# A change to a kernel

A Trainium2 kernel in raw Bass. Each change is traced through the code before it is run; then its result is given, and at the end why.

## The inputs

From the reference program:

~~~python
kernel_name = 'mk_macaron_d2_jaxref_r8_26ffb4'
~~~

The reference program's inputs, by name, type and shape:

~~~text
L0_attn_hidden_states: float32 [16, 256, 128]
L0_attn_attention_mask: int32 [4, 512]
L0_attn_Wq: float32 [128, 128]
L0_attn_bq: float32 [128]
L0_attn_Wqa: float32 [128, 128]
L0_attn_bqa: float32 [128]
L0_attn_Wk: float32 [128, 128]
L0_attn_bk: float32 [128]
L0_attn_Wka: float32 [128, 128]
L0_attn_bka: float32 [128]
L0_attn_Wv: float32 [128, 128]
L0_attn_bv: float32 [128]
L0_attn_gamma: float32 [128]
L0_attn_beta: float32 [128]
L0_ffn_gate_w: float32 [16, 128]
L0_ffn_w_gate_up: float32 [16, 128, 128]
L0_ffn_w_down: float32 [16, 64, 128]
L0_ffn_shared_w_gate: float32 [352, 128]
L0_ffn_shared_w_up: float32 [352, 128]
L0_ffn_shared_w_down: float32 [128, 352]
L0_ffn_shared_gate_w: float32 [1, 128]
L1_attn_Wq: float32 [128, 128]
L1_attn_bq: float32 [128]
L1_attn_Wk: float32 [128, 128]
L1_attn_bk: float32 [128]
L1_ffn_Wr1: float32 [64, 128]
L1_ffn_br1: float32 [64]
L1_ffn_Wr2: float32 [8, 64]
L1_ffn_br2: float32 [8]
L1_ffn_W1: float32 [8, 512, 128]
L1_ffn_b1: float32 [8, 512]
L1_ffn_W2: float32 [8, 128, 512]
L1_ffn_b2: float32 [8, 128]
~~~

## The kernel

This version passes the check below. Parts that the changes do not touch are left out, as marked.

~~~python
from contextlib import ExitStack
import concourse.bass as bass
from concourse import mybir
ALU = mybir.AluOpType
ACT = mybir.ActivationFunctionType
F32 = mybir.dt.float32
F32R = mybir.dt.float32r
AX_X = mybir.AxisListType.X
P = 128
D = 128
TILES = 4
GTOK = TILES * P
SEQ = 256
GROUPS = 8
E0, F0 = 16, 64
PAIRS = E0 // 2
SHARED = 352
SH_ROWS = [128, 128, 96]
N0 = PAIRS + len(SH_ROWS)
E1, H1 = 8, 512
CH1 = H1 // P
N1 = E1 * CH1
RING = 4
LO = 32
HI_BY_ACT = (1, 3)
EPS = 1e-5
BIG = 1.0e30
INV = float(D) ** -0.5
C_G, C_H, C_D = 0, E0 * F0, 2 * E0 * F0
C_SG = C_D + PAIRS * D
C_SU, C_SD = C_SG + SHARED, C_SG + 2 * SHARED
W0_COLS = C_SD + len(SH_ROWS) * D
W1_COLS = E1 * H1
W0_PARTS = 4
W0_PART = W0_COLS // W0_PARTS
SMALL = [
    ("ident", P), ("gate0", E0 + 1), ("tie", TILES * E0),
    ("wr1", 64), ("wr2", E1), ("b1", N1), ("b2", E1), ("br1", 1), ("gamma", 1), ("beta", 1),
    ("bq", 1), ("bk", 1), ("wq", D), ("wqa", D), ("wk", D), ("wka", D), ("wv", D), ("bq_row", D), ("bqa_row", D),
    ("bka_row", D), ("bv_row", D), ("ones_row", P), ("wq1", D), ("wk1", D), ("bq1", 1), ("bk1", 1), ("tri0", SEQ),
    ("tri1", P),
]
FIRST_SMALL = P + E0 + 1 + TILES * E0
SMALL_AT = {}
SMALL_COLS = 0
for _n, _w in SMALL:
    SMALL_AT[_n] = (SMALL_COLS, _w)
    SMALL_COLS += _w
def program(nc, x_in, small_in, sel_in, w0_in, w1_in, w2_in, out):
    x_dram = x_in.rearrange("a (b p) d -> p (a b) d", p=P)
    out_dram = out.rearrange("a (b p) d -> p (a b) d", p=P)
    with ExitStack() as ctx:
        def sb(name, shape, dt=F32):
            return ctx.enter_context(nc.sbuf_tensor(name, shape, dt))
        def sem(name):
            return ctx.enter_context(nc.semaphore(name))
        X = sb("x_sb", [P, GROUPS * TILES, D])
        small = sb("small_sb", [P, SMALL_COLS])
        def split_weights(name, cols):
            high = sb(name + "_high", [P, cols], F32R)
            with nc.sbuf_tensor(name + "_raw", [P, cols], F32) as raw:
                pass
            return high, sb(name + "_low", [P, cols], F32R), raw
        w0h, w0l, w0raw = split_weights("w0", W0_COLS)
        w1h, w1l, w1raw = split_weights("w1", W1_COLS)
        w2h, w2l, w2raw = split_weights("w2", W1_COLS)
        work = sb("work", [P, 2, RING, GTOK])
        with nc.sbuf_tensor("attn", [P, 2, RING, GTOK], F32) as attn:
            pass
        hi = sb("hi", [P, RING, GTOK], F32R)
        lo = sb("lo", [P, RING, GTOK], F32R)
        with nc.sbuf_tensor("sel_raw", [64, PAIRS + 1 + E1, P], F32) as sel_raw:
            pass
        sel = sb("sel", [64, PAIRS + 1 + E1, P], F32R)
        xn = sb("xn", [P, 2, TILES, D])
        xT = sb("xT", [P, 2, GTOK])
        xh, xl = sb("xh", [P, 2, GTOK], F32R), sb("xl", [P, 2, GTOK], F32R)
        combT = sb("combT", [64, 2, GTOK], F32R)
        comb_bc = sb("comb_bc", [P, 2, GTOK])
        term = sb("term", [P, 2, GTOK])
        yT = sb("yT", [P, GTOK])
        hr = sb("hr", [65, GTOK])
        st = sb("st", [P, 2, TILES, 6])
        mv = sb("mv", [P, 2, TILES, 2])
        ve = sb("ve", [P, 2, TILES])
        rstd = sb("rstd", [P, 2, TILES])
        mhalf = sb("mhalf", [P, TILES])
        cm = sb("cm", [P, TILES, P], F32R)
        hold = sb("hold", [P, 1])
        rt = sb("rt", [P, 8, TILES * (E0 + 1)])
        mx = sb("mx", [P, 8, TILES])
        rsum = sb("rsum", [P, 2, TILES])
        rinv = sb("rinv", [P, 2, TILES])
        bank = [ctx.enter_context(nc.psum_tensor(f"bank{i}", [P, GTOK], F32)) for i in range(8)]
        GATE, UP = bank[0:2], bank[2:4]
        RINGB = [bank[0], bank[1], bank[2], bank[7]]
        YB = [bank[3], bank[4]]
        Y0, CB, TB, RB = bank[4], bank[5], bank[6], bank[6]
        CB2 = [bank[5], bank[7]]
        def cst(name, rows=P):
            a, w = SMALL_AT[name]
            return small[0:rows, a:a + w]
        ident = cst("ident")
        s_small, s_small2, s_sel_raw = sem("s_first_small_loaded"), sem("s_small_loaded"), sem("s_sel_loaded")
        s_x0, s_x1 = sem("s_first_x_loaded"), sem("s_x_loaded")
        s_raw = [sem(f"s_w0_raw{n}_loaded") for n in range(W0_PARTS)]
        s_raw1, s_raw2 = sem("s_w1_loaded"), sem("s_w2_loaded")
        s_w12h, s_w12l = sem("s_w12_high"), sem("s_w12_low")
        s_wh, s_wl = sem("s_weights_high"), sem("s_weights_low")
        s_mhalf, s_sel, s_hr1 = sem("s_minus_half"), sem("s_selectors"), sem("s_hr_ones")
        s_out = sem("s_out")
        s_ve, s_rstd, s_xn = sem("s_var_eps"), sem("s_rstd"), sem("s_xn")
        s_T, s_xh, s_xl = sem("s_xn_transposed"), sem("s_xT_high"), sem("s_xT_low")
        s_ct = sem("s_comb_transposed_copied")
        s_yT, s_xo = sem("s_yT"), sem("s_x_updated_by_ffn")
        s_oT = sem("s_out_transposed")
        r0 = {n: sem("s0_" + n) for n in ("chain", "logits", "d", "exp", "comb", "combT")}
        s_up, s_silu, s_t, s_u, s_uh, s_ul, s_dn = (sem("s0_" + n) for n in ("up", "silu", "gated", "scaled", "high", "low", "down"))
        s_gate, s_cb = sem("s0_gate"), sem("s0_comb_bc")
        r1 = {n: sem("s1_" + n) for n in ("chain", "hid", "gelu", "logits", "d", "exp", "comb", "combT")}
        s1_up, s1_he, s1_hiA, s1_hiD, s1_lo, s1_Y = (sem("s1_" + n) for n in ("up", "gelu_f", "high_act", "high_dve", "low", "down"))
        s1_cbp, s1_cb, s1_term, s1_acc = (sem("s1_" + n) for n in ("comb_bc_psum", "comb_bc", "term", "acc"))
        ROUTE, WIDTH = (r0, r1), (E0 + 1, E1)
        A0N = ("chain", "ve1", "rstd1", "ve2", "rstd2", "xn", "T", "hT", "q", "k", "qt", "v", "qT", "kT", "l1", "d1",
               "vc", "e1", "wq", "pool", "mixed", "l2", "mixt", "mtok", "d2", "e2", "w2", "pk", "x")
        a0 = {n: sem("a0_" + n) for n in A0N}
        A1N = ("chain", "ve1", "rstd1", "xn", "T", "xT", "q", "k", "qT", "kT", "s", "nmax", "e", "a", "aT", "aTc", "o", "x")
        a1 = {n: sem("a1_" + n) for n in A1N}
        block = ctx.enter_context(nc.Block())
        def tile_of(g, j):
            return X[:, bass.ds(g * TILES + j, 1), :]
        def group_of(g):
            return X[:, bass.ts(g, TILES), :]
        def t4(ap):
            return ap.rearrange("p (j d) -> p j d", j=TILES)
        def over(col, n):
            return col.unsqueeze(2).broadcast_to([P, TILES, n])
        def down_w(w, k):
            if k < PAIRS:
                return w[:, C_D + k * D:C_D + (k + 1) * D]
            s = k - PAIRS
            return w[0:SH_ROWS[s], C_SD + s * D:C_SD + (s + 1) * D]
        def up_w(w, k, gate):
            if k < PAIRS:
                a = (C_G if gate else C_H) + k * P
                return w[:, a:a + P]
            s = k - PAIRS
            a = (C_SG if gate else C_SU) + s * P
            return w[:, a:a + SH_ROWS[s]]
        def rows(k):
            return P if k < PAIRS else SH_ROWS[k - PAIRS]
        class Chain:
            def __init__(self, eng, s, base):
                self.eng, self.s, self.base, self.n = eng, s, base, 0
            def mark(self, ins):
                self.n += 1
                ins.then_inc(self.s, 1)
            def need(self):
                self.eng.wait_ge(self.s, self.base + self.n)
        def ffn_groups(eng, f, kind, occ, front, back, finish, fronted=False, then=None):
            def after(m, r, g, p):
                return (kind, m + 1, r + 1, g + 1, 1 - p)
            if not fronted:
                front(8 * f, 8 * occ, 0, 0)
            back(8 * f, 8 * occ, 0, 0, after(8 * f, 8 * occ, 0, 0))
            with eng.Fori(0, GROUPS // 2 - 1) as i:
                for p in (1, 0):
                    g = i * 2 + (2 - p)
                    back(g + 8 * f, g + 8 * occ, g, p, after(g + 8 * f, g + 8 * occ, g, p))
            last = (8 * f + GROUPS - 1, 8 * occ + GROUPS - 1, GROUPS - 1)
            back(*last, (GROUPS - 1) % 2, then)
            finish(*last)
        THEN_FFN1 = (1, 2 * GROUPS, 0, 0, 0)
        def slot0(p, k):
            q = p * N0 + k
            return q % RING if q < 16 else (q - 16) % 3
        def soon0(p, k):
            return (p * N0 + k) % (2 * N0) in (0, 1, 2, 19, 20, 21)
        @block.sync
        def _(sp):
            sp.dma_start(X[:, 0:TILES, :], x_dram[:, 0:TILES, :]).then_inc(s_x0, 16)
            sp.dma_start(small[:, 0:FIRST_SMALL], small_in[:, 0:FIRST_SMALL]).then_inc(s_small, 16)
            sp.dma_start(sel_raw[:], sel_in).then_inc(s_sel_raw, 16)
            for n in range(W0_PARTS):
                part = slice(n * W0_PART, (n + 1) * W0_PART)
                sp.dma_start(w0raw[:, part], w0_in[:, part]).then_inc(s_raw[n], 16)
            sp.dma_start(X[:, TILES:, :], x_dram[:, TILES:, :]).then_inc(s_x1, 16)
            sp.dma_start(small[:, FIRST_SMALL:], small_in[:, FIRST_SMALL:]).then_inc(s_small2, 16)
            sp.dma_start(w1raw[:], w1_in).then_inc(s_raw1, 16)
            sp.dma_start(w2raw[:], w2_in).then_inc(s_raw2, 16)
            with sp.Fori(0, GROUPS) as g:
                sp.wait_ge(s_xo, g + 3 * GROUPS + 2)
                sp.dma_start(out_dram[:, bass.ts(g, TILES), :], group_of(g)).then_inc(s_out, 16)
            sp.wait_ge(s_out, 16 * GROUPS)
        @block.gpsimd
        def _(pool):
            nc.gpsimd.memset(mhalf[:], -0.5).then_inc(s_mhalf, 1)
            pool.wait_ge(s_mhalf, 1)
            def power(s_in, s_done, n, p):
                pool.wait_ge(s_in, n + 1)
                nc.gpsimd.tensor_tensor(rstd[:, p, :], ve[:, p, :], mhalf[:], ALU.pow).then_inc(s_done, 1)
            def ffn0(m, r, g, p, nxt):
                for k in range(N0):
                    if k == 0 and nxt:
                        power(s_ve, s_rstd, m + 1, 1 - p)
                    M, n = rows(k), slot0(p, k)
                    pool.wait_ge(s_uh, r * N0 + k + 1)
                    nc.gpsimd.tensor_tensor(lo[0:M, n, :], work[0:M, 1, n, :], hi[0:M, n, :].bitcast(F32), ALU.subtract).then_inc(s_ul, 1)
            def ffn1(m, r, g, p, nxt):
                for e in range(E1):
                    if e == 1 and nxt:
                        power(s_ve, s_rstd, m + 1, 1 - p)
                    if e:
                        pool.wait_ge(s1_term, r * E1 + e + 1)
                        if e > 1:
                            pool.wait_ge(s1_acc, r * (E1 - 1) + e - 1)
                        nc.gpsimd.tensor_tensor(yT[:], yT[:], term[:, e % 2, :], ALU.add).then_inc(s1_acc, 1)
            def front(m, r, g, p):
                power(s_ve, s_rstd, m, p)
            none = lambda *a: None
            QUARTER = W1_COLS // (GROUPS // 2)
            def attn(names, s, split):
                with pool.Fori(0, GROUPS // 2) as i:
                    for a, b in names:
                        for p in (0, 1):
                            power(s[a], s[b], i * 2 + p, p)
                    if split:
                        for n, (wl, raw, wh) in enumerate(((w1l, w1raw, w1h), (w2l, w2raw, w2h))):
                            pool.wait_ge(s_w12h, i * 2 + n + 1)
                            part = bass.ts(i, QUARTER)
                            nc.gpsimd.tensor_tensor(wl[:, part], raw[:, part], wh[:, part].bitcast(F32),
                                                    ALU.subtract).then_inc(s_w12l, 1)
            ffn_groups(pool, 0, 0, 0, front, ffn0, none)
            attn([("ve1", "rstd1"), ("ve2", "rstd2")], a0, True)
            ffn_groups(pool, 1, 0, 1, front, ffn0, none, then=THEN_FFN1)
            ffn_groups(pool, 2, 1, 0, front, ffn1, none, fronted=True)
            attn([("ve1", "rstd1")], a1, False)
            ffn_groups(pool, 3, 1, 1, front, ffn1, none)
        @block.scalar
        def _(act):
            A = nc.scalar.activation
            act.wait_ge(s_sel_raw, 16)
            A(sel[:], sel_raw[:], ACT.Copy).then_inc(s_sel, 1)
            for n in range(W0_PARTS):
                part = slice(n * W0_PART, (n + 1) * W0_PART)
                act.wait_ge(s_raw[n], 16)
                A(w0h[:, part], w0raw[:, part], ACT.Copy).then_inc(s_wh, 1)
            act.wait_ge(s_small2, 16)
            def take_xT(m, p):
                act.wait_ge(s_T, m + 1)
                A(xT[:, p, :], TB[:], ACT.Copy)
                A(xh[:, p, :], TB[:], ACT.Copy).then_inc(s_xh, 1)
            def route_exp(s, r, width):
                act.wait_ge(s["d"], r + 1)
                A(rt[:, 1, 0:TILES * width], rt[:, 0, 0:TILES * width], ACT.Exp).then_inc(s["exp"], 1)
            def take_comb(s, r, m, p):
                act.wait_ge(s["combT"], r + 1)
                A(combT[:, p, :], RB[0:64, :], ACT.Copy).then_inc(s_ct, 1)
            def hidden(r):
                act.wait_ge(r1["hid"], r + 1)
                A(hr[0:64, :], RB[0:64, :], ACT.Gelu, bias=cst("br1", 64)).then_inc(r1["gelu"], 1)
            def front0(m, r, g, p):
                take_xT(m, p)
                route_exp(r0, r, E0 + 1)
                take_comb(r0, r, m, p)
            def take_y(r):
                act.wait_ge(s_dn, r * N0)
                A(yT[:], Y0[:], ACT.Copy).then_inc(s_yT, 1)
            def back0(m, r, g, p, nxt):
                def high(k):
                    M, n = rows(k), slot0(p, k)
                    act.wait_ge(s_u, r * N0 + k + 1)
                    if soon0(p, k) and not (isinstance(g, int) and g == 0 and k < 3):
                        act.wait_ge(s_dn, r * N0 + k - 2)
                    A(hi[0:M, n, :], work[0:M, 1, n, :], ACT.Copy).then_inc(s_uh, 1)
                kind, mn, rn, gn, pn = nxt or (None,) * 5
                for k in range(N0):
                    M = rows(k)
                    act.wait_ge(s_gate, r * N0 + k + 1)
                    A(work[0:M, 0, slot0(p, k), :], GATE[(p + k) % 2][0:M, :], ACT.Silu).then_inc(s_silu, 1)
                    if k == 1 and not (isinstance(g, int) and g == 0):
                        take_y(r)
                    if k:
                        high(k - 1)
                    if nxt and k == 4:
                        take_xT(mn, pn)
                    if kind == 1 and k == 6:
                        hidden(rn)
                    if nxt and k == 7:
                        route_exp(ROUTE[kind], rn, WIDTH[kind])
                    if nxt and k == 10:
                        take_comb(ROUTE[kind], rn, mn, pn)
                high(N0 - 1)
            def finish0(m, r, g):
                take_y(r + 1)
            def front1(m, r, g, p):
                take_xT(m, p)
                hidden(r)
                route_exp(r1, r, E1)
                take_comb(r1, r, m, p)
            def back1(m, r, g, p, nxt):
                for kk in range(N1):
                    e, c = divmod(kk, CH1)
                    act.wait_ge(s1_up, r * N1 + kk + 1)
                    b = small[:, SMALL_AT["b1"][0] + kk:SMALL_AT["b1"][0] + kk + 1]
                    A(work[:, 0, kk % RING, :], RINGB[kk % RING][:], ACT.Gelu, bias=b).then_inc(s1_he, 1)
                    if c in HI_BY_ACT:
                        A(hi[:, kk % RING, :], RINGB[kk % RING][:], ACT.Gelu, bias=b).then_inc(s1_hiA, 1)
                    if c == 1:
                        act.wait_ge(s1_cbp, r * E1 + e + 1)
                        A(comb_bc[:, e % 2, :], CB[:], ACT.Copy).then_inc(s1_cb, 1)
                    if nxt and kk == 11:
                        take_xT(m + 1, 1 - p)
                    if nxt and kk == 16:
                        hidden(r + 1)
                    if nxt and kk == 22:
                        route_exp(r1, r + 1, E1)
                    if nxt and kk == 30:
                        take_comb(r1, r + 1, m + 1, 1 - p)
            none = lambda *a: None
            def attn0():
                def softmax_exp(n, d, e, p):
                    act.wait_ge(a0[d], n + 1)
                    for j in range(TILES):
                        cols = slice(j * D, (j + 1) * D)
                        ins = A(work[:, p, 1, cols], bank[p][:, cols], ACT.Exp, bias=mx[:, p, j:j + 1], scale=INV,
                                accum_out=rsum[:, p, j:j + 1])
                    ins.then_inc(a0[e], 1)
                QUARTER = W1_COLS // (GROUPS // 2)
                act.wait_ge(s_raw1, 16)
                act.wait_ge(s_raw2, 16)
                with act.Fori(0, GROUPS // 2) as i:
                    for p in (0, 1):
                        act.wait_ge(a0["T"], i * 2 + p + 1)
                        A(xT[:, p, :], bank[6 + p][:], ACT.Identity, bias=cst("beta"), scale=cst("gamma"))\
                            .then_inc(a0["hT"], 1)
                    for p in (0, 1):
                        act.wait_ge(a0["q"], i * 2 + p + 1)
                        A(attn[:, 0, p, :], bank[p][:], ACT.Identity, bias=cst("bq")).then_inc(a0["qT"], 1)
                        act.wait_ge(a0["k"], i * 2 + p + 1)
                        A(attn[:, 0, 2 + p, :], bank[2 + p][:], ACT.Identity, bias=cst("bk")).then_inc(a0["kT"], 1)
                        act.wait_ge(a0["v"], i * 2 + p + 1)
                        A(comb_bc[:, p, :], bank[6 + p][:], ACT.Copy).then_inc(a0["vc"], 1)
                    for p in (0, 1):
                        softmax_exp(i * 2 + p, "d1", "e1", p)
                    for wh, raw in ((w1h, w1raw), (w2h, w2raw)):
                        part = bass.ts(i, QUARTER)
                        A(wh[:, part], raw[:, part], ACT.Copy).then_inc(s_w12h, 1)
                    for p in (0, 1):
                        softmax_exp(i * 2 + p, "d2", "e2", p)
            def attn1():
                with act.Fori(0, GROUPS // 2) as i:
                    for p in (0, 1):
                        act.wait_ge(a1["T"], i * 2 + p + 1)
                        A(xT[:, p, :], bank[6 + p][:], ACT.Copy).then_inc(a1["xT"], 1)
                    for p in (0, 1):
                        act.wait_ge(a1["q"], i * 2 + p + 1)
                        A(attn[:, 0, p, :], bank[p][:], ACT.Identity, bias=cst("bq1")).then_inc(a1["qT"], 1)
                        act.wait_ge(a1["k"], i * 2 + p + 1)
                        A(attn[:, 0, 2 + p, :], bank[2 + p][:], ACT.Identity, bias=cst("bk1")).then_inc(a1["kT"], 1)
                    for p in (0, 1):
                        act.wait_ge(a1["nmax"], i * 2 + p + 1)
                        for j in range(TILES):
                            cols = slice((j % 2) * SEQ, (j % 2 + 1) * SEQ)
                            ins = A(work[:, p, j // 2, cols], bank[4 * (j // 2) + p][:, cols], ACT.Exp,
                                    bias=mx[:, p, j:j + 1], scale=INV, accum_out=rsum[:, p, j:j + 1])
                        ins.then_inc(a1["e"], 1)
                    for p in (0, 1):
                        act.wait_ge(a1["aT"], i * 2 + p + 1)
                        A(attn[:, 1, 2 * p, :], bank[2 + p][:], ACT.Copy)
                        A(attn[:, 1, 2 * p + 1, :], bank[6 + p][:], ACT.Copy).then_inc(a1["aTc"], 1)
            act.wait_ge(s_hr1, 1)
            ffn_groups(act, 0, 0, 0, front0, back0, finish0)
            attn0()
            ffn_groups(act, 1, 0, 1, front0, back0, finish0, then=THEN_FFN1)
            ffn_groups(act, 2, 1, 0, front1, back1, none, fronted=True)
            attn1()
            ffn_groups(act, 3, 1, 1, front1, back1, none)
        @block.tensor
        def _(pe):
            MM = nc.tensor.matmul
            def three(dst, w_hi, w_lo, x_hi, x_lo, start, stop):
                MM(dst, w_hi, x_hi, start=start, stop=False)
                MM(dst, w_hi, x_lo, start=False, stop=False)
                return MM(dst, w_lo, x_hi, start=False, stop=stop)
            def transpose4(dst, src, n=P):
                for j in range(TILES):
                    last = nc.tensor.transpose(dst[0:n, j * P:(j + 1) * P], src(j), ident)
                return last
            def is_first(g):
                return isinstance(g, int) and g == 0
            def front_T(m, p):
                pe.wait_ge(s_xn, m + 1)
                transpose4(TB, lambda j: xn[:, p, j, :]).then_inc(s_T, 1)
            def logits0(m, r, p):
                pe.wait_ge(s_xl, m + 1)
                for j in range(TILES):
                    last = MM(RB[:, j * 32:j * 32 + E0 + 1], xT[:, p, j * P:(j + 1) * P], cst("gate0"),
                              start=True, stop=True)
                last.then_inc(r0["logits"], 1)
            def comb_T(s, r):
                pe.wait_ge(s["comb"], r + 1)
                transpose4(RB, lambda j: cm[:, j, :].bitcast(F32)).then_inc(s["combT"], 1)
            def out_T(s, count):
                pe.wait_ge(s, count)
                transpose4(TB, lambda j: yT[:, j * P:(j + 1) * P]).then_inc(s_oT, 1)
            def hidden(m, r, p):
                pe.wait_ge(s_xl, m + 1)
                MM(RB[0:64, :], cst("wr1"), xT[:, p, :], start=True, stop=True).then_inc(r1["hid"], 1)
            def logits1(r):
                pe.wait_ge(r1["gelu"], r + 1)
                for j in range(TILES):
                    last = MM(RB[:, j * 32:j * 32 + E1], hr[0:65, j * P:(j + 1) * P], cst("wr2", 65),
                              start=True, stop=True)
                last.then_inc(r1["logits"], 1)
            def front0(m, r, g, p):
                front_T(m, p)
                logits0(m, r, p)
                comb_T(r0, r)
            def up0(m, r, p, k):
                if k >= N0:
                    return up0(m + 1, r + 1, 1 - p, k - N0)
                M = rows(k)
                if k == 0:
                    pe.wait_ge(s_xl, m + 1)
                if k >= 2 or not is_first(r):
                    pe.wait_ge(s_silu, r * N0 + k - 1)
                three(GATE[(p + k) % 2][0:M, :], up_w(w0h, k, True), up_w(w0l, k, True), xh[:, p, :], xl[:, p, :],
                      True, True).then_inc(s_gate, 1)
                if k >= 2 or not is_first(r):
                    pe.wait_ge(s_t, r * N0 + k - 1)
                three(UP[(p + k) % 2][0:M, :], up_w(w0h, k, False), up_w(w0l, k, False), xh[:, p, :], xl[:, p, :],
                      True, True).then_inc(s_up, 1)
            def spread0(m, r, p, k):
                if k >= N0:
                    return spread0(m + 1, r + 1, 1 - p, k - N0)
                if k > PAIRS:
                    return
                if k == 0:
                    pe.wait_ge(s_ct, m + 1)
                if k >= 2:
                    pe.wait_ge(s_u, r * N0 + k - 1)
                elif not is_first(r):
                    pe.wait_ge(s_u, (r - 1) * N0 + PAIRS if k == 0 else r * N0)
                MM(CB2[(p + k) % 2][:], sel[:, k, :], combT[:, p, :], start=True, stop=True).then_inc(s_cb, 1)
            def down0(r, p, k):
                M, n = rows(k), slot0(p, k)
                if k == 0 and not is_first(r):
                    pe.wait_ge(s_yT, r)
                pe.wait_ge(s_ul, r * N0 + k + 1)
                three(Y0[:], down_w(w0h, k), down_w(w0l, k), hi[0:M, n, :], lo[0:M, n, :],
                      k == 0, k == N0 - 1).then_inc(s_dn, 1)
            def back0(m, r, g, p, nxt):
                kind, mn, rn, gn, pn = nxt or (None,) * 5
                last = N0 if kind == 0 else 0
                if is_first(g):
                    up0(m, r, p, 0)
                    up0(m, r, p, 1)
                    spread0(m, r, p, 0)
                for k in range(N0):
# ... lines 461 to 475 left out
                    if nxt and k == 4:
                        logits0(mn, rn, pn) if kind == 0 else hidden(mn, rn, pn)
                    if kind == 1 and k == 5:
                        logits1(rn)
                    if nxt and k == 9:
                        comb_T(ROUTE[kind], rn)
            def finish0(m, r, g):
                down0(r, g % 2, N0 - 1)
                out_T(s_yT, r + 1)
            def front1(m, r, g, p):
                front_T(m, p)
                hidden(m, r, p)
                logits1(r)
                comb_T(r1, r)
            def up1(m, r, p, kk):
                if kk >= N1:
                    return up1(m + 1, r + 1, 1 - p, kk - N1)
                if kk == 0:
                    pe.wait_ge(s_xl, m + 1)
                ws = slice(kk * P, (kk + 1) * P)
                three(RINGB[kk % RING][:], w1h[:, ws], w1l[:, ws], xh[:, p, :], xl[:, p, :], True, True).then_inc(s1_up, 1)
            def back1(m, r, g, p, nxt):
                def down(kk):
                    e, c = divmod(kk, CH1)
                    first = is_first(r)
                    if c == 0:
                        if e >= 1 or not first:
                            pe.wait_ge(s1_cb, r * E1 + e)
                        if e >= 2 or not first:
                            pe.wait_ge(s1_term, r * E1 + e - 1)
                        MM(CB[:], sel[:, PAIRS + 1 + e, :], combT[:, p, :], start=True, stop=True).then_inc(s1_cbp, 1)
                    ws = slice(kk * P, (kk + 1) * P)
                    pe.wait_ge(s1_lo, r * N1 + kk + 1)
                    last = three(YB[e % 2][:], w2h[:, ws], w2l[:, ws], hi[:, kk % RING, :], lo[:, kk % RING, :],
                                 c == 0, c == CH1 - 1)
                    if c == CH1 - 1:
                        last.then_inc(s1_Y, 1)
                if is_first(g):
                    for kk in range(RING - 1):
                        up1(m, r, p, kk)
                for kk in range(N1):
                    if kk + RING - 1 < N1 or nxt:
                        up1(m, r, p, kk + RING - 1)
                    if kk == 0:
                        pe.wait_ge(s_ct, m + 1)
                    down(kk)
                    if kk == 1 and not is_first(g):
                        out_T(s1_acc, r * (E1 - 1))
                    if nxt and kk == 8:
                        pe.wait_ge(s_xo, m + 1)
                        front_T(m + 1, 1 - p)
                    if nxt and kk == 12:
                        hidden(m + 1, r + 1, 1 - p)
                    if nxt and kk == 15:
                        logits1(r + 1)
                    if nxt and kk == 26:
                        comb_T(r1, r + 1)
            def finish1(m, r, g):
                out_T(s1_acc, (r + 1) * (E1 - 1))
            def tok_major(dst, src, w, bias=None):
                if bias:
                    row = cst(bias, 1).unsqueeze(1).broadcast_to([1, TILES, D])
                    MM(dst[:], cst("ones_row", 1), row, start=True, stop=False)
                for j in range(TILES):
                    last = MM(dst[:, j * D:(j + 1) * D], src[:, j * P:(j + 1) * P], w, start=not bias,
                              stop=(not bias or j == TILES - 1))
                return last
            def attn0():
                tri0, tri1 = cst("tri0"), cst("tri1")
                with pe.Fori(0, GROUPS // 2) as i:
# ... lines 546 to 548 left out
                    for p in (0, 1):
                        pe.wait_ge(a0["hT"], i * 2 + p + 1)
                        MM(bank[p][:], cst("wq"), xT[:, p, :], start=True, stop=True).then_inc(a0["q"], 1)
                        MM(bank[2 + p][:], cst("wk"), xT[:, p, :], start=True, stop=True).then_inc(a0["k"], 1)
                        tok_major(bank[6 + p], xT[:, p, :], cst("wv"), "bv_row").then_inc(a0["v"], 1)
                        tok_major(bank[4 + p], xT[:, p, :], cst("wq"), "bq_row").then_inc(a0["qt"], 1)
                        pe.wait_ge(a0["qT"], i * 2 + p + 1)
                        tok_major(bank[p], attn[:, 0, p, :], cst("wqa"), "bqa_row").then_inc(a0["l1"], 1)
                    for p in (0, 1):
                        pe.wait_ge(a0["wq"], i * 2 + p + 1)
                        pe.wait_ge(a0["kT"], i * 2 + p + 1)
                        for b in (0, 1):
                            w = lambda j: work[:, p, 2, j * D:(j + 1) * D]
                            MM(bank[2 + p][:, b * SEQ:(b + 1) * SEQ], w(2 * b), tri0, start=True, stop=False)
                            last = MM(bank[2 + p][:, b * SEQ + P:(b + 1) * SEQ], w(2 * b + 1), tri1, start=False, stop=True)
                        last.then_inc(a0["pool"], 1)
                    for p in (0, 1):
                        pe.wait_ge(a0["mixed"], i * 2 + p + 1)
# ... lines 567 to 569 left out
                    for p in (0, 1):
# ... lines 571 to 573 left out
                        for b in (0, 1):
                            MM(dst(2 * b), tri0[:, 0:P], w(2 * b), start=True, stop=True)
                            MM(dst(2 * b + 1), tri0[:, P:SEQ], w(2 * b), start=True, stop=False)
                            last = MM(dst(2 * b + 1), tri1, w(2 * b + 1), start=False, stop=True)
                        last.then_inc(a0["pk"], 1)
            def attn1():
                with pe.Fori(0, GROUPS // 2) as i:
# ... lines 581 to 583 left out
                    for p in (0, 1):
                        pe.wait_ge(a1["xT"], i * 2 + p + 1)
                        MM(bank[p][:], cst("wq1"), xT[:, p, :], start=True, stop=True).then_inc(a1["q"], 1)
                        MM(bank[2 + p][:], cst("wk1"), xT[:, p, :], start=True, stop=True).then_inc(a1["k"], 1)
                    for p in (0, 1):
                        pe.wait_ge(a1["qT"], i * 2 + p + 1)
                        pe.wait_ge(a1["kT"], i * 2 + p + 1)
                        for j in range(TILES):
                            b = j // 2
                            last = MM(bank[4 * b + p][:, (j % 2) * SEQ:(j % 2 + 1) * SEQ],
                                      attn[:, 0, p, j * P:(j + 1) * P],
                                      attn[:, 0, 2 + p, b * SEQ:(b + 1) * SEQ], start=True, stop=True)
                        last.then_inc(a1["s"], 1)
                    for p in (0, 1):
# ... lines 598 to 604 left out
                    for p in (0, 1):
                        pe.wait_ge(a1["aTc"], i * 2 + p + 1)
                        for j in range(TILES):
                            b = j // 2
                            dst = bank[p][:, j * D:(j + 1) * D]
                            MM(dst, ident, xn[:, p, j, :], start=True, stop=False)
                            for h in (0, 1):
                                last = MM(dst, attn[:, 1, 2 * p + h, j * P:(j + 1) * P], xn[:, p, 2 * b + h, :],
# ... lines 613 to 617 left out
            pe.wait_ge(s_hr1, 1)
            ffn_groups(pe, 0, 0, 0, front0, back0, finish0)
            pe.wait_ge(s_small2, 16)
            attn0()
            ffn_groups(pe, 1, 0, 1, front0, back0, finish0, then=THEN_FFN1)
            pe.wait_ge(s_w12l, GROUPS)
            ffn_groups(pe, 2, 1, 0, front1, back1, finish1, fronted=True)
            attn1()
            ffn_groups(pe, 3, 1, 1, front1, back1, finish1)
        @block.vector
        def _(dve):
            V = nc.vector
# ... lines 630 to 638 left out
            def variance(ch, src, p):
                for j in range(TILES):
                    last = V.bn_stats(st[:, p, j, :], src(j))
                ch.mark(last)
                yield
                ch.need()
                V.memset(hold[:], 0.0)
                for j in range(TILES):
                    last = V.bn_aggr(mv[:, p, j, :], st[:, p, j, :])
                ch.mark(last)
                yield
                ch.need()
            def plus_eps(p):
                return V.tensor_scalar(ve[:, p, :], mv[:, p, :, 1], EPS, None, ALU.add)
            def normed(src, p):
                for j in range(TILES):
                    last = V.tensor_scalar(xn[:, p, j:j + 1, :], src(j), mv[:, p, j, 0:1], rstd[:, p, j:j + 1],
                                           ALU.subtract, ALU.mult)
                return last
            def stats(ch, m, g, p):
                yield from variance(ch, lambda j: tile_of(g, j), p)
                plus_eps(p).then_inc(s_ve, 1)
            def norm(m, g, p):
                dve.wait_ge(s_rstd, m + 1)
                normed(lambda j: tile_of(g, j), p).then_inc(s_xn, 1)
            def split(m, p):
                dve.wait_ge(s_xh, m + 1)
                V.tensor_tensor(xl[:, p, :], TB[:], xh[:, p, :].bitcast(F32), ALU.subtract).then_inc(s_xl, 1)
            def tab(i, w):
                return rt[:, i, 0:TILES * w].rearrange("p (j e) -> p j e", j=TILES)
            def route_max(ch, s, r, E, w):
                lg = RB[:, 0:TILES * 32].rearrange("p (j e) -> p j e", j=TILES)
                dve.wait_ge(s["logits"], r + 1)
                ch.mark(V.tensor_reduce(mx[:, 0, :], lg[:, :, 0:E], AX_X, ALU.max))
                if w > E:
                    V.tensor_scalar(tab(0, w)[:, :, E:w], lg[:, :, E:w], -1.0, None, ALU.mult)
                yield
                ch.need()
                V.tensor_tensor(tab(0, w)[:, :, 0:E], lg[:, :, 0:E], over(mx[:, 0, :], E), ALU.subtract)\
                    .then_inc(s["d"], 1)
# ... lines 679 to 712 left out
            def comb_parts(ch, s, src, w):
                ch.mark(V.tensor_scalar(cm[:, :, 0:w], src, 0.5, None, ALU.mult))
                yield
                ch.need()
                V.scalar_tensor_tensor(cm[:, :, LO:LO + w], src, 0.5, cm[:, :, 0:w].bitcast(F32), ALU.mult,
                                       ALU.subtract).then_inc(s["comb"], 1)
            def route0(ch, r):
                w = E0 + 1
                yield from route_max(ch, r0, r, E0, w)
                yield
                yield from route_top2(ch, r0, r, E0, w)
                dve.wait_ge(r0["exp"], r + 1)
                ex = tab(1, w)
                V.tensor_scalar(mx[:, 4, :], ex[:, :, E0], 1.0, None, ALU.add)
                ch.mark(V.tensor_tensor(tab(4, E0), ex[:, :, 0:E0], tab(3, E0), ALU.mult))
                yield
                ch.need()
                V.tensor_reduce(mx[:, 5, :], tab(4, E0), AX_X, ALU.add)
                ch.mark(V.reciprocal(tab(7, w)[:, :, E0], mx[:, 4, :]))
                yield
                ch.need()
                ch.mark(V.reciprocal(mx[:, 6, :], mx[:, 5, :]))
                yield
                ch.need()
                ch.mark(V.tensor_tensor(tab(7, w)[:, :, 0:E0], tab(4, E0), over(mx[:, 6, :], E0), ALU.mult))
                yield
                ch.need()
                yield from comb_parts(ch, r0, tab(7, w), w)
                assert ch.n == K0C, ch.n
            def route1(ch, r):
                yield from route_max(ch, r1, r, E1, E1)
                yield
                yield from route_top2(ch, r1, r, E1, E1)
                dve.wait_ge(r1["exp"], r + 1)
                ex = tab(1, E1)
                V.tensor_reduce(mx[:, 5, :], ex, AX_X, ALU.add)
# ... lines 749 to 756 left out
                ch.need()
                yield from comb_parts(ch, r1, tab(7, E1), E1)
                assert ch.n == K1C, ch.n
            def all_of(steps):
                for _ in steps:
                    pass
            def add_out(g, n):
                dve.wait_ge(s_oT, n)
                V.tensor_tensor(group_of(g), group_of(g), t4(TB[:]), ALU.add).then_inc(s_xo, 1)
            def front0(m, r, g, p):
                ch = Chain(dve, r0["chain"], r * K0C)
                all_of(stats(ch, m, g, p))
                norm(m, g, p)
                split(m, p)
                all_of(route0(ch, r))
                if isinstance(m, int) and m == 0:
                    dve.wait_ge(s_x1, 16)
            def some(steps, n):
                for _ in range(n):
                    next(steps, None)
            def back0(m, r, g, p, nxt):
                kind, mn, rn, gn, pn = nxt or (None,) * 5
                if nxt:
                    ch = Chain(dve, ROUTE[kind]["chain"], rn * (K0C, K1C)[kind])
                    ahead = stats(ch, mn, gn, pn)
                    routing = (route0, route1)[kind](ch, rn)
                for k in range(N0):
                    M, n = rows(k), slot0(p, k)
                    S, U = work[0:M, 0, n, :], work[0:M, 1, n, :]
# ... lines 786 to 788 left out
                    if nxt:
                        if k <= 1:
                            some(ahead, 1)
                        if k >= 6 + kind:
                            some(routing, 2)
                    dve.wait_ge(s_cb, r * (PAIRS + 1) + min(k, PAIRS) + 1)
# ... lines 795 to 804 left out
                    if nxt and k == 4:
                        split(mn, pn)
                    if nxt and k >= 5 + kind:
                        some(routing, 3)
                    if nxt and k == 9:
                        all_of(routing)
            def finish(m, r, g):
                add_out(g, m + 1)
            def front1(m, r, g, p):
                ch = Chain(dve, r1["chain"], r * K1C)
                all_of(stats(ch, m, g, p))
                norm(m, g, p)
                split(m, p)
                all_of(route1(ch, r))
            def back1(m, r, g, p, nxt):
                NA = len(HI_BY_ACT)
                ND = CH1 - NA
                seen_a = seen_d = 0
                if nxt:
                    ch = Chain(dve, r1["chain"], (r + 1) * K1C)
                    ahead = stats(ch, m + 1, g + 1, 1 - p)
                    routing = route1(ch, r + 1)
                for kk in range(N1):
                    e, c = divmod(kk, CH1)
                    he, h, l = work[:, 0, kk % RING, :], hi[:, kk % RING, :], lo[:, kk % RING, :]
                    dve.wait_ge(s1_he, r * N1 + kk + 1)
                    if c in HI_BY_ACT:
                        seen_a += 1
                        dve.wait_ge(s1_hiA, r * (E1 * NA) + seen_a)
                    else:
                        seen_d += 1
                        V.tensor_scalar(h, he, 1.0, None, ALU.mult).then_inc(s1_hiD, 1)
                        if nxt and 3 <= kk <= 7:
                            next(ahead, None)
                        if nxt and kk >= 19:
                            next(routing, None)
                        dve.wait_ge(s1_hiD, r * (E1 * ND) + seen_d)
                    V.tensor_tensor(l, he, h.bitcast(F32), ALU.subtract).then_inc(s1_lo, 1)
                    if c == 3 and e:
                        weigh(r, e - 1)
                    if kk == 5 and (not isinstance(g, int) or g > 0):
                        add_out(g - 1, m)
                    if nxt and kk == 7:
                        all_of(ahead)
                    if nxt and kk == 9:
                        norm(m + 1, g + 1, 1 - p)
                    if nxt and kk == 13:
                        split(m + 1, 1 - p)
                    if nxt and 19 <= kk < 27:
                        next(routing, None)
                        next(routing, None)
                    if nxt and kk == 27:
                        all_of(routing)
                weigh(r, E1 - 1)
            def weigh(r, e):
                dve.wait_ge(s1_Y, r * E1 + e + 1)
                dve.wait_ge(s1_cb, r * E1 + e + 1)
                if e >= 3:
                    dve.wait_ge(s1_acc, r * (E1 - 1) + e - 2)
                dst = term[:, e % 2, :] if e else yT[:]
                b = SMALL_AT["b2"][0] + e
                V.scalar_tensor_tensor(dst, YB[e % 2][:], small[:, b:b + 1], comb_bc[:, e % 2, :], ALU.add,
                                       ALU.mult).then_inc(s1_term, 1)
            def both(first, second):
                for _ in first:
                    next(second, None)
                all_of(second)
            def attn0():
                s = a0
                with dve.Fori(0, GROUPS // 2) as i:
# ... lines 875 to 888 left out
                    def maximum(p, lsem, dsem):
                        dve.wait_ge(s[lsem], i * 2 + p + 1)
                        ch.mark(V.tensor_reduce(mx[:, 2 + p, :], t4(bank[p][:]), AX_X, ALU.max))
                        yield
                        ch.need()
                        V.tensor_scalar(mx[:, p, :], mx[:, 2 + p, :], -INV, None, ALU.mult).then_inc(s[dsem], 1)
                    def weights(p, esem, bysem, wsem):
                        dve.wait_ge(s[esem], i * 2 + p + 1)
                        ch.mark(V.reciprocal(rinv[:, p, :], rsum[:, p, :]))
                        yield
                        ch.need()
                        dve.wait_ge(s[bysem], i * 2 + p + 1)
                        for j in range(TILES):
                            cols = slice(j * D, (j + 1) * D)
                            last = V.scalar_tensor_tensor(work[:, p, 2, cols], work[:, p, 1, cols], rinv[:, p, j:j + 1],
                                                          bank[4 + p][:, cols], ALU.mult, ALU.mult)
                        last.then_inc(s[wsem], 1)
                    def mix(p):
                        dve.wait_ge(s["pool"], i * 2 + p + 1)
                        V.tensor_tensor(attn[:, 1, p, :], bank[2 + p][:], attn[:, 0, 2 + p, :], ALU.mult)\
                            .then_inc(s["mixed"], 1)
                    def update(p):
                        dve.wait_ge(s["vc"], i * 2 + p + 1)
                        dve.wait_ge(s["pk"], i * 2 + p + 1)
                        ch.mark(V.tensor_tensor(term[:, p, :], bank[2 + p][:], comb_bc[:, p, :], ALU.mult))
                        yield
                        ch.need()
                        ch.mark(V.tensor_tensor(group_of(i * 2 + p), group_of(i * 2 + p), t4(term[:, p, :]), ALU.add))
# ... lines 917 to 926 left out
            def attn1():
                s = a1
                with dve.Fori(0, GROUPS // 2) as i:
                    ch = Chain(dve, s["chain"], i * KA1)
                    def layer_norm(p):
                        yield from variance(ch, lambda j: tile_of(i * 2 + p, j), p)
                        plus_eps(p).then_inc(s["ve1"], 1)
                        yield
                        dve.wait_ge(s["rstd1"], i * 2 + p + 1)
                        normed(lambda j: tile_of(i * 2 + p, j), p).then_inc(s["xn"], 1)
                    def maximum(p):
                        dve.wait_ge(s["s"], i * 2 + p + 1)
                        for b in (0, 1):
                            last = V.tensor_reduce(mx[:, 2 + p, 2 * b:2 * b + 2],
                                                   bank[4 * b + p][:].rearrange("q (j t) -> q j t", j=2), AX_X, ALU.max)
                        ch.mark(last)
                        yield
                        ch.need()
                        V.tensor_scalar(mx[:, p, :], mx[:, 2 + p, :], -INV, None, ALU.mult).then_inc(s["nmax"], 1)
# ... lines 946 to 968 left out
                    assert ch.n == KA1, ch.n
            ffn_groups(dve, 0, 0, 0, front0, back0, finish)
            dve.wait_ge(s_xo, 1 + GROUPS)
            attn0()
            ffn_groups(dve, 1, 0, 1, front0, back0, finish, then=THEN_FFN1)
            dve.wait_ge(s_xo, 1 + 2 * GROUPS)
            ffn_groups(dve, 2, 1, 0, front1, back1, finish, fronted=True)
            dve.wait_ge(s_xo, 1 + 3 * GROUPS)
            attn1()
            ffn_groups(dve, 3, 1, 1, front1, back1, finish)
K0C, K1C, KA0, KA1 = 18, 17, 22, 14
def kernel(**inputs):
    import numpy as np
    import concourse.bacc as bacc
    from concourse import mybir as mb
    from concourse.bass_utils import run_bass_kernel_spmd as run
    a = {k: np.asarray(v) for k, v in inputs.items()}
    def col(v):
        out = np.zeros((P, 1), np.float32)
        out[:v.shape[0], 0] = v
        return out
    def block_of(v, width):
        out = np.zeros((P, width), np.float32)
        out[:v.shape[0], :v.shape[1]] = v
        return out
    tok = np.arange(SEQ)
    mean_to = (tok[:, None] <= tok[None, :]) / (tok[None, :] + 1.0)
    tie = np.tile(np.arange(E0, 0, -1, dtype=np.float32), TILES)
    sel0 = np.zeros((64, PAIRS + 1, P), np.float32)
    sel1 = np.zeros((64, E1, P), np.float32)
    for base in (0, LO):
        for k in range(PAIRS):
            sel0[base + 2 * k, k, 0:F0] = 1
            sel0[base + 2 * k + 1, k, F0:P] = 1
        sel0[base + E0, PAIRS, :] = 1
        for e in range(E1):
            sel1[base + e, e, :] = 1
    wr2 = np.concatenate([a["L1_ffn_Wr2"].T, a["L1_ffn_br2"][None, :]], axis=0)
    parts = {
# ... lines 1008 to 1018 left out
        "ones_row": np.ones((P, P)), "ident": np.eye(P), "tri0": mean_to[0:P, :], "tri1": mean_to[P:SEQ, P:SEQ],
        "tie": np.broadcast_to(tie, (P, TILES * E0)),
    }
    small = np.concatenate([np.asarray(parts[n], np.float32) for n, _ in SMALL], axis=1)
# ... lines 1023 to 1037 left out
    args = [nc.dram_tensor(n, v.shape, mb.dt.from_np(v.dtype), kind="ExternalInput").ap() for n, v in arrays.items()]
    args.append(nc.dram_tensor("out", arrays["x"].shape, F32, kind="ExternalOutput").ap())
# ... lines 1040 to 1043 left out
~~~

## The check

Each version is built for the chip and then run in the instruction-level simulator with its race detector on. The run must end, and the outputs must be finite and agree with the reference within bounds. A version can fail by a data race, a semaphore race, a deadlock, NaN or inf, wrong values, a read of memory that it has not written, or a refusal by the build. The simulator fills memory that was never written with NaN and refuses most reads of bytes that still belong to an earlier tile.

## Change 1, to the kernel above

~~~diff
--- before.py
+++ after.py
@@ -1,3 +1,4 @@
+import math
 from contextlib import ExitStack
 import concourse.bass as bass
 from concourse import mybir
@@ -85,6 +86,7 @@
         ve = sb("ve", [P, 2, TILES])
         rstd = sb("rstd", [P, 2, TILES])
         mhalf = sb("mhalf", [P, TILES])
+        euler = sb("euler", [P, TILES * (E0 + 1)])
         cm = sb("cm", [P, TILES, P], F32R)
         hold = sb("hold", [P, 1])
         rt = sb("rt", [P, 8, TILES * (E0 + 1)])
@@ -195,12 +197,19 @@
         @block.gpsimd
         def _(pool):
             nc.gpsimd.memset(mhalf[:], -0.5).then_inc(s_mhalf, 1)
-            pool.wait_ge(s_mhalf, 1)
+            nc.gpsimd.memset(euler[:], math.e).then_inc(s_mhalf, 1)
+            pool.wait_ge(s_mhalf, 2)
             def power(s_in, s_done, n, p):
                 pool.wait_ge(s_in, n + 1)
                 nc.gpsimd.tensor_tensor(rstd[:, p, :], ve[:, p, :], mhalf[:], ALU.pow).then_inc(s_done, 1)
+            def route_exp(kind, r):
+                s, n = ROUTE[kind], TILES * WIDTH[kind]
+                pool.wait_ge(s["d"], r + 1)
+                nc.gpsimd.tensor_tensor(rt[:, 1, 0:n], euler[:, 0:n], rt[:, 0, 0:n], ALU.pow).then_inc(s["exp"], 1)
             def ffn0(m, r, g, p, nxt):
                 for k in range(N0):
+                    if k == 7 and nxt:
+                        route_exp(nxt[0], nxt[2])
                     if k == 0 and nxt:
                         power(s_ve, s_rstd, m + 1, 1 - p)
                     M, n = rows(k), slot0(p, k)
@@ -208,6 +217,8 @@
                     nc.gpsimd.tensor_tensor(lo[0:M, n, :], work[0:M, 1, n, :], hi[0:M, n, :].bitcast(F32), ALU.subtract).then_inc(s_ul, 1)
             def ffn1(m, r, g, p, nxt):
                 for e in range(E1):
+                    if e == 6 and nxt:
+                        route_exp(1, r + 1)
                     if e == 1 and nxt:
                         power(s_ve, s_rstd, m + 1, 1 - p)
                     if e:
@@ -215,8 +226,12 @@
                         if e > 1:
                             pool.wait_ge(s1_acc, r * (E1 - 1) + e - 1)
                         nc.gpsimd.tensor_tensor(yT[:], yT[:], term[:, e % 2, :], ALU.add).then_inc(s1_acc, 1)
-            def front(m, r, g, p):
+            def front0(m, r, g, p):
                 power(s_ve, s_rstd, m, p)
+                route_exp(0, r)
+            def front1(m, r, g, p):
+                power(s_ve, s_rstd, m, p)
+                route_exp(1, r)
             none = lambda *a: None
             QUARTER = W1_COLS // (GROUPS // 2)
             def attn(names, s, split):
@@ -230,12 +245,12 @@
                             part = bass.ts(i, QUARTER)
                             nc.gpsimd.tensor_tensor(wl[:, part], raw[:, part], wh[:, part].bitcast(F32),
                                                     ALU.subtract).then_inc(s_w12l, 1)
-            ffn_groups(pool, 0, 0, 0, front, ffn0, none)
+            ffn_groups(pool, 0, 0, 0, front0, ffn0, none)
             attn([("ve1", "rstd1"), ("ve2", "rstd2")], a0, True)
-            ffn_groups(pool, 1, 0, 1, front, ffn0, none, then=THEN_FFN1)
-            ffn_groups(pool, 2, 1, 0, front, ffn1, none, fronted=True)
+            ffn_groups(pool, 1, 0, 1, front0, ffn0, none, then=THEN_FFN1)
+            ffn_groups(pool, 2, 1, 0, front1, ffn1, none, fronted=True)
             attn([("ve1", "rstd1")], a1, False)
-            ffn_groups(pool, 3, 1, 1, front, ffn1, none)
+            ffn_groups(pool, 3, 1, 1, front1, ffn1, none)
         @block.scalar
         def _(act):
             A = nc.scalar.activation
@@ -250,9 +265,6 @@
                 act.wait_ge(s_T, m + 1)
                 A(xT[:, p, :], TB[:], ACT.Copy)
                 A(xh[:, p, :], TB[:], ACT.Copy).then_inc(s_xh, 1)
-            def route_exp(s, r, width):
-                act.wait_ge(s["d"], r + 1)
-                A(rt[:, 1, 0:TILES * width], rt[:, 0, 0:TILES * width], ACT.Exp).then_inc(s["exp"], 1)
             def take_comb(s, r, m, p):
                 act.wait_ge(s["combT"], r + 1)
                 A(combT[:, p, :], RB[0:64, :], ACT.Copy).then_inc(s_ct, 1)
@@ -261,7 +273,6 @@
                 A(hr[0:64, :], RB[0:64, :], ACT.Gelu, bias=cst("br1", 64)).then_inc(r1["gelu"], 1)
             def front0(m, r, g, p):
                 take_xT(m, p)
-                route_exp(r0, r, E0 + 1)
                 take_comb(r0, r, m, p)
             def take_y(r):
                 act.wait_ge(s_dn, r * N0)
@@ -286,8 +297,6 @@
                         take_xT(mn, pn)
                     if kind == 1 and k == 6:
                         hidden(rn)
-                    if nxt and k == 7:
-                        route_exp(ROUTE[kind], rn, WIDTH[kind])
                     if nxt and k == 10:
                         take_comb(ROUTE[kind], rn, mn, pn)
                 high(N0 - 1)
@@ -296,7 +305,6 @@
             def front1(m, r, g, p):
                 take_xT(m, p)
                 hidden(r)
-                route_exp(r1, r, E1)
                 take_comb(r1, r, m, p)
             def back1(m, r, g, p, nxt):
                 for kk in range(N1):
@@ -313,8 +321,6 @@
                         take_xT(m + 1, 1 - p)
                     if nxt and kk == 16:
                         hidden(r + 1)
-                    if nxt and kk == 22:
-                        route_exp(r1, r + 1, E1)
                     if nxt and kk == 30:
                         take_comb(r1, r + 1, m + 1, 1 - p)
             none = lambda *a: None
~~~

### Trace

**Step 1. The diff, hunk by hunk.**
- `import math` is added, for `math.e`.
- `euler` is a new SBUF tensor `[P, 68]` fp32, 272 bytes per partition.
- GpSimd preamble: a second memset, and the `s_mhalf` wait goes from 1 to 2.
- GpSimd `route_exp(kind, r)`: waits on `s["d"]`, reads `euler` and `rt[:, 0]`, writes `rt[:, 1]`, increments `s["exp"]`.
- `ffn0`: calls it at `k == 7`, before `lo` of 7.
- `ffn1`: calls it at `e == 6`, before the add for 6.
- `front` becomes `front0` and `front1`; the `ffn_groups` calls follow.
- ScalarE: `route_exp` is removed, with its calls in `front0`, `back0` (k == 7), `front1` and `back1` (kk == 22).

**Step 2. Space.** The largest parts in bytes: X 16384, small 2248 × 4 = 8992, w0 2 × 16640, w1 and w2 4 × 16384, work 16384, hi and lo 16384, sel 8704, xn/xT/xh/xl/combT/comb_bc/term together 28672, yT and hr 4096, the rest about 4756. The total is about 203188, and 272 more gives 203460. The Trainium skill's SBUF page gives about 208 KiB usable (212992), so the tensor fits.

**Step 3. Operand legality and first write.** The new op has two SBUF inputs and an SBUF output, all fp32, all `[P, n]` with n = 68 or 32. GpSimd touches no PSUM here. The same engine already runs `ALU.pow` on fp32 in `power`. `euler` is written by `memset(euler[:], math.e)`, and `pool.wait_ge(s_mhalf, 2)` needs both increments before any read. No other engine waits on `s_mhalf` in the printed lines. e raised to x is exp(x), so the values keep their meaning.

**Step 4. Ordering of rt.** DVE writes `rt[:, 0]` and increments `s["d"]`; for `E0` columns the extra `V.tensor_scalar(tab(0, w)[:, :, E:w]...)` comes earlier in the same generator, exactly where ScalarE used to read it. Is it complete when `d` is seen? The `d` instruction follows it on the in-order DVE queue, and the Vector page says the next op does not start until the pipe empties, though it warns that this is no visibility fence. The DVE side is unchanged and a cross-engine wait stands between. The next write of `rt[:, 0]` comes after DVE's `exp` wait. Nothing new is exposed by moving the reader.

**Step 5. Waits removed from ScalarE.** The removed wait is on `d`. The following `take_comb` waits on `combT`, which PE raises after `comb`, which DVE raises after `exp`. In `back1` each gelu waits on `s1_up`, and each `comb_bc` copy on `s1_cbp`; PE waited for `s1_term` before that. None leans on `d`.

**Step 6. `front0` and `front1`.** For f = 0, r = 0: power(0), then a wait for `d` ≥ 1. DVE reaches `d` after `norm`, `split` and PE logits, none of which needs more from GpSimd than `rstd`. For f = 1 and f = 3, r = 8, which matches DVE's r. For f = 2 `fronted=True`, so the exp for r = 0 comes from `nxt = THEN_FFN1`: `route_exp(1, 0)`. The counts agree.

**Step 7. `ffn0` at k == 7: can it lock?** GpSimd gets there after `lo` of 6, hence `s_uh` ≥ 11r + 7, hence ScalarE's `high(6)`. The removed ScalarE exp also came after `high(6)`, in its k == 7 trip. For kind 0, DVE's first three routing steps come at k = 5, and `d` is in the second. For kind 1 they come at k = 6. PE gives logits at k == 4 and `logits1` at k == 5, needing earlier `lo` slots only. If DVE blocks on `exp` in trip 7, u(6) is already issued and `lo` of 6 can finish. This place holds.

**Step 8. `ffn1` at e == 6: what comes before it on GpSimd?** The e = 5 trip runs first:
`pool.wait_ge(s1_term, r * E1 + e + 1)`, which is 8r + 6. `s1_term` rises once per `weigh`, so a count of 8r + 6 needs `weigh(r, 5)`. Only then does GpSimd reach `route_exp(1, r + 1)`.

DVE issues `weigh(r, e - 1)` under `if c == 3 and e:`. For argument 3 that is kk = 19, for 4 it is kk = 23, for 5 it is kk = 27 (e = 6, c = 3). So the new exp cannot start until DVE has passed the `weigh` of kk = 27.

**Step 9. Where does DVE wait for exp?** In `route1`: `dve.wait_ge(r1["exp"], r + 1)` after `route_max`, one bare yield and `route_top2`. Steps of `routing` per trip: kk = 19 gives 2 (c = 3), 20 gives 3 (c = 0: one plus two), 21 gives 2, 22 gives 3, 23 gives 2, 24 gives 3, 25 gives 2, 26 gives 3. The cumulative counts are 2, 5, 7, 10, 12, 15, 17, 20. Only at kk = 27, after `weigh(r, 5)`, does `all_of(routing)` drain the rest.

**Step 10. Does the wait fall before kk = 27?** `route_top2` is left out, so its yields must be bounded. `K0C` is 18: variance marks 2, route_max 1, the printed tail of `route0` 4, `comb_parts` 1, leaving 10 marks for `route_top2`. In every printed generator a mark is followed by at most one yield. With 10 yields there, 12 come before the exp wait, so the 13th step meets it, at kk = 24. It would escape only if 20 or more yields stood before it. Even `K1C` = 17, less 2, 1 and 1, leaves at most 13 marks, so about 15 yields, still inside kk = 25.

**Step 11. The cycle.** In f = 2, g = 0, r = 0, with `nxt` set: DVE stands at about kk = 24 on r1 `exp` ≥ 2. That count is raised only by GpSimd's `route_exp(1, 1)` at e == 6. GpSimd stands in e = 5 on `s1_term` ≥ 6, while DVE has issued `weigh` of 0 to 4, count 5. The sixth is behind DVE's own wait. ScalarE and PE stop soon after for lack of `s1_lo`. The old exp sat at ScalarE's kk == 22, which needed `s1_up` of 22 and `d` from kk = 19, and no `weigh(5)`, so it did not close this loop.

**Step 12. Anything met earlier?** f = 0, attention 0 and f = 1 show no fault in steps 3 to 7. The stall does not depend on timing: both waits sit in fixed program order. The only soft point is the yield count in unprinted `route_top2`, where the mark totals leave a wide margin. The forecast is a hang in the first group of the second-layer FFN, DVE waiting for `exp` and GpSimd for `s1_term`.

Verdict before the run: it deadlocks (chance of passing: 4 in 100).

### Result

The version deadlocked.

~~~text
DeadlockException: Deadlock detected!
simulate(): machine quiescent with 53 timeline(s) still parked — deadlock:
  core 0 I-11507: parked on SemWait { wait: SyncWait { sync_type: semaphore, id: 127, ant_name: Some("s_x_updated_by_ffn"), wait_mode: sem_ge_reg, wait_value: None, wait_reg: Some("SP_tmp_68") }, receive_overhead_ns: 0 }
  core 0 I-1578: parked on SemWait { wait: SyncWait { sync_type: semaphore, id: 152, ant_name: Some("s1_up"), wait_mode: sem_ge_imm, wait_value: Some(29), wait_reg: None }, receive_overhead_ns: 8 }
  core 0 I-4602: parked on SemWait { wait: SyncWait { sync_type: semaphore, id: 156, ant_name: Some("s1_low"), wait_mode: sem_ge_imm, wait_value: Some(25), wait_reg: None }, receive_overhead_ns: 29 }
[cut]
~~~

## Trying a fix

Step 11 found this cycle. PE's `s1_low` wait for 25 is `down(24)`, so DVE stops before that `lo`; ScalarE's `s1_up` wait for 29 is kk = 28. Before `e == 4`, GpSimd needs only `weigh(r, 3)`, issued in kk = 19 before `d`.

~~~diff
--- before.py
+++ after.py
@@ -218,5 +218,5 @@
             def ffn1(m, r, g, p, nxt):
                 for e in range(E1):
-                    if e == 6 and nxt:
+                    if e == 4 and nxt:
                         route_exp(1, r + 1)
                     if e == 1 and nxt:
~~~

At `e == 4` GpSimd has finished the add for 3, whose `weigh` precedes DVE's `d` increment, so the exponential cannot wait on work behind DVE's `exp` wait. While it waits for `d`, three adds of the group are done, and `weigh` of 4 and 5 need only two and three. Counts and space stay unchanged. The remaining risk is an error in the later groups or in pow's values that the hang hid. Chance of passing: 90 in 100.

The patched version passed the check.

The run confirms that the cycle is gone and that the `euler` and pow operands pass; a chip was not used. The patch cures the fault. At `e == 4` the exponential gives up no part of the change: it stands between the adds for 3 and 4, and `weigh(r, 4)` comes after `d` anyway. `e == 5` would also follow a `weigh` issued by kk = 23, but it relies on the yields of the left-out `route_top2`.

## Why change 1 failed

The rule comes from the code: two in-order queues stop for good when each stands at a wait whose increment the other issues only after its own wait. Before the change the exp ran on ScalarE at kk == 22, behind no wait on `s1_term` of its own and behind none of PE's that needs a `weigh` issued after `d`, so no `weigh` of the same group had to come between `d` and `exp`. A chip would hang too (not run).

The trace in hindsight. The forecast was right. Steps 8 to 11 decided it, and they hold: the sixth `s1_term` comes only in kk = 27, and DVE meets the exp wait before that. Step 10 put that wait at the 13th routing step, in kk = 24, and rested on the unprinted `route_top2`, bounded through `K0C`. The parked counts fit this but do not single it out: PE's wait for 25 puts DVE's stop after the `lo` of kk = 23 and before that of kk = 24, which allows the 11th, 12th or 13th step. The printed messages do not show the waits of DVE and GpSimd themselves; those are read from the code. The counts also place the stall in the r = 0 group of f = 2, so f = 0, attention 0 and f = 1 ran through. The pass of the patched version shows that the simulator accepts the `euler` and pow operands; what pow does on a chip was not run.

To carry over. When an operation moves to another engine's in-order queue, list the waits standing before it there, and check that the increments they need are not issued behind the wait that its own result satisfies, counting generator steps per trip.
